# A change to a kernel

A Trainium2 kernel in raw Bass. Each change is traced through the code before it is run; then its result is given, and at the end why.

## The inputs

The reference program's inputs, by name, type and shape:

~~~text
x: float32 [8, 256, 128]
ctx_768: float32 [8, 256, 96]
L0_xattn_W_Q: float32 [128, 128]
L0_xattn_W_K: float32 [96, 128]
L0_xattn_W_V: float32 [96, 128]
L0_xattn_W_O: float32 [128, 128]
L0_xattn_ln_lat_g: float32 [128]
L0_xattn_ln_lat_b: float32 [128]
L0_xattn_ln_in_g: float32 [96]
L0_xattn_ln_in_b: float32 [96]
L0_ffn_W_r: float32 [128, 128]
L0_ffn_W_k: float32 [128, 128]
L0_ffn_W_v: float32 [128, 128]
L0_ffn_mu_r: float32 [128]
L0_ffn_mu_k: float32 [128]
L1_xattn_Wq: float32 [128, 128]
L1_xattn_bq: float32 [128]
L1_xattn_Wk: float32 [96, 128]
L1_xattn_bk: float32 [128]
L1_xattn_Wv: float32 [96, 128]
L1_xattn_bv: float32 [128]
L1_xattn_W1: float32 [128, 256]
L1_xattn_b1: float32 [256]
L1_xattn_W2: float32 [256, 128]
L1_xattn_b2: float32 [128]
L1_ffn_router_w: float32 [8, 128]
L1_ffn_w_gate: float32 [8, 256, 128]
L1_ffn_w_up: float32 [8, 256, 128]
L1_ffn_w_down: float32 [8, 128, 256]
L2_xattn_Wq: float32 [128, 128]
L2_xattn_bq: float32 [128]
L2_xattn_Wk: float32 [96, 128]
L2_xattn_bk: float32 [128]
L2_xattn_Wv: float32 [96, 128]
L2_xattn_bv: float32 [128]
L2_xattn_Wo: float32 [128, 128]
L2_xattn_bo: float32 [128]
L2_ffn_ln_g: float32 [128]
L2_ffn_ln_b: float32 [128]
L2_ffn_rW: float32 [128, 8]
L2_ffn_rb: float32 [8]
L2_ffn_W1: float32 [8, 128, 256]
L2_ffn_b1: float32 [8, 256]
L2_ffn_W2: float32 [8, 256, 128]
L2_ffn_b2: float32 [8, 128]
L3_xattn_ln1_g: float32 [128]
L3_xattn_ln1_b: float32 [128]
L3_xattn_ln2_g: float32 [96]
L3_xattn_ln2_b: float32 [96]
L3_xattn_Wq: float32 [128, 128]
L3_xattn_bq: float32 [128]
L3_xattn_Wk: float32 [96, 128]
L3_xattn_bk: float32 [128]
L3_xattn_Wv: float32 [96, 128]
L3_xattn_bv: float32 [128]
L3_xattn_Wo: float32 [128, 128]
L3_xattn_bo: float32 [128]
L3_ffn_gate_w: float32 [8, 128]
L3_ffn_w1: float32 [8, 128, 128]
L3_ffn_w2: float32 [8, 128, 128]
L3_ffn_w3: float32 [8, 128, 128]
L3_ffn_w1s: float32 [1, 128, 128]
L3_ffn_w2s: float32 [1, 128, 128]
L3_ffn_w3s: float32 [1, 128, 128]
~~~

## The kernel

This version passes the check below. Parts that the changes do not touch are left out, as marked.

~~~python
from contextlib import ExitStack
import math
import concourse.bass as bass
from concourse import mybir
import numpy as np
F32 = mybir.dt.float32
BF16 = mybir.dt.bfloat16
I32 = mybir.dt.int32
ALU = mybir.AluOpType
ACT = mybir.ActivationFunctionType
AX = mybir.AxisListType.X
P = 128
B = 8
T = 256
D = 128
C = 96
NT = B * T // P
EPS = 1e-5
NBLK = 4
BLK = B * T // NBLK
BT = BLK // P
E = 8
HEADS = {"att0": 8, "att1": 16, "att2": 8}
SLOTS = {
    "att0": [(0, 0), (0, 1), (1, 0), (1, 1), (0, 2), (2, 0)],
    "att1": [(0, 0), (0, 1), (1, 0), (1, 1), (0, 2), (2, 0), (1, 2), (2, 1), (2, 2)],
    "att2": [(0, 0), (0, 1), (1, 0), (1, 1), (0, 2), (2, 0)],
}
TWO_ONES = float(np.array([0x3F803F80], np.uint32).view(np.float32)[0])
MAXROW = 96
PACKS = {
    "consts": [("ident", 128), ("index", 8), ("upper", 128), ("iota", 128), ("earlier", 64), ("fulls", 8)],
    "att0": [("wq", 128), ("wk", 128), ("wv", 128), ("xg", 1), ("xb", 1), ("cg", 1), ("cb", 1), ("wo", 128)],
    "ffn0": [("wr", 128), ("wk", 128), ("wv", 128), ("mur", 1), ("muk", 1)],
    "att1": [("wq", 128), ("wk", 128), ("wv", 128), ("bq", 1), ("bk", 1), ("bv", 256),
             ("w1", 256), ("b1", 2), ("w2", 256), ("bo", 128)],
    "moe1": [("router", 8), ("experts", 6144)],
    "att2": [("wq", 128), ("wk", 128), ("wv", 128), ("bq", 1), ("bk", 1), ("bv", 128), ("wo", 128), ("bo", 128)],
    "moe2": [("router", 8), ("rb", 8), ("xg", 1), ("xb", 1), ("w1", 2048), ("b1", 16), ("w2", 2048), ("b2", 128)],
    "att3": [("wq", 128), ("wk", 128), ("wv", 128), ("bq", 1), ("bk", 1), ("bv", 128), ("wo", 128), ("bo", 128),
             ("xg", 1), ("xb", 1), ("cg", 1), ("cb", 1)],
    "moe3": [("router", 8), ("w1", 9 * 128), ("w3", 9 * 128), ("w2", 9 * 128)],
}
STAGES = [s for s in PACKS if s != "consts"]
ATT = ("att0", "att1", "att2")
FLOWS = {"att0": ("att0", "att1"), "att2": ("att2",)}
EARLY = ("att2", 0)
EARLY_BEATS = [(), (), (), (0, 1), (2, 3), (4, 5), (6,), (7,)]
MOE = ("moe1", "moe2", "moe3")
SORTED = ("moe1",)
EXPERT = {"moe1": 768}
PARTS = 2
FIRST_PART = 5
PART = (range(0, 2 * FIRST_PART), range(2 * FIRST_PART, NT))
NORMED = (range(0, 8), range(8, 10), range(10, NT))
CHUNKS = ((0, 1, 2, 3), (4, 5, 6, 7), (8, 9), (10, 11, 12, 13), (14, 15))
FIRST_CHUNK = 3
def part_tiles(g):
    return E + (2 * P * len(PART[g]) - E) // P
PART_AT = (0, part_tiles(0))
TILES = (part_tiles(0), part_tiles(1))
ALL_TILES = sum(TILES)
AHEAD = 6
ALONE = (PART_AT[1] - 1, PART_AT[1])
KEPT = 4
BACK = 16
SORT_STEPS = {"stats": ((-1, 6), (0, 3)), "rstd": ((-1, 7), (0, 4)), "norm": ((-1, 9), (0, 7)), "logits": (0, 12),
              "top": (1, 1), "exp": (1, 1), "first": (1, 2), "second": (1, 3), "mark": (1, 3), "rank": (1, 7),
              "place": (1, 4), "weigh": (1, 5), "load": (2, 6)}
TURN_STEPS = ((-1, 11), (-1, 13), (0, 10))
SEND_STEPS = ((1, 4, range(0, 5)), (2, 4, range(5, 10)))
ZERO_STEPS = range(-14, -2)
ZEROINGS = len(ZERO_STEPS) + 1
SORT_BEATS = {"norm": (-1, 0), "turn": (0, 1), "logits": 2, "top": 3, "exp": 3, "first": (4, 5), "second": (6, 7),
              "mark": 7, "rank": 7, "place": (8, 9, 11), "weigh": 10}
# ... lines 76 to 81 stand in the diff
GROUP = 4
STRIP = P // GROUP
REGIONS = 2
COL_BEAT = {8: 3, 16: 6}
GROUP_LAG = 5
VALUE_BEAT = 4
NORM_BEAT = {8: 4, 16: 7}
PLACE_BEAT = {8: 5, 16: 7}
MIX_BEATS = {"stats": (5, 5), "rstd": (6, 6), "norm": (7, 10), "turn": (3, 5), "turned": (4, 6), "rk": (6, 10), "gate": (7, 11),
             "gated": (5, 6), "mixed": (6, 7)}
CHAIN = ("turn", "finish", "turn_o", "ot", "proj", "hid", "proj2", "residual")
CHAIN_BEATS = {8: (1, 2, 4, 5, 6, None, None, 7), 16: (1, 2, 4, 5, 6, 7, 9, 10)}
H = HEADS
PER_BATCH = {s: (1, 8) for s in ATT}
PER_MIX = {"ffn0": (1, 8)}
ALL_ATT = {s: (1, 8) for s in (*ATT, "att3")}
AT_ONCE = ("moe1", "moe2", "att3", "moe3")
GROUPS = {s: PART if s in SORTED else (range(0, NT - BT), range(NT - BT, NT)) for s in ("moe1", "moe2", "att3", "moe3")}
ROUTE_STEPS = {"moe1": 41, "moe2": 21, "moe3": 17}
NORM_GROUPS = {s: (len(NORMED), 1) if s in SORTED else (2, 1) for s in AT_ONCE}
CHUNKED = {s: (len(CHUNKS), 1) for s in SORTED}
EVENTS = {
    "stats_taken": {**PER_BATCH, **NORM_GROUPS},
    "moments_ready": {**PER_BATCH, **NORM_GROUPS},
    "var_ready": {**PER_BATCH, **NORM_GROUPS},
    "rstd_ready": {**PER_BATCH, **NORM_GROUPS},
    "z_ready": {**PER_BATCH, **{s: (4, 1) for s in AT_ONCE}, **CHUNKED},
    "zt_psum": {**PER_BATCH, **{s: (4, 1) for s in AT_ONCE}, **CHUNKED, "att3": (8, 1)},
    "zt_ready": {**PER_BATCH, **{s: (4, 1) for s in AT_ONCE}, **CHUNKED, "att3": (8, 1)},
    "x_plus": {"moe2": (2, 1)},
    "x_updated": {**ALL_ATT, "moe2": (8, 4), "moe3": (1, 4)},
    "joined": {s: (NT, 1) for s in SORTED},
    "qk_psum": ALL_ATT,
    "v_psum": ALL_ATT,
    "qk_ready": ALL_ATT,
    "v_ready": ALL_ATT,
    "o_ready": ALL_ATT,
    "ot_psum": ALL_ATT,
    "ot_ready": ALL_ATT,
    "proj_psum": ALL_ATT,
    "xb_ready": {s: (1, 8) for s in ("att1", "att2", "att3")},
    "qk0_ready": PER_BATCH, "qkrest_ready": PER_BATCH, "qk1_ready": PER_BATCH, "qk2_ready": PER_BATCH,
    "rows_psum": {s: (H[s], 8) for s in ATT},
    "max_done": {s: (H[s], 8) for s in ATT},
    "max_split": {s: (3, 8) for s in ATT},
    "max_ready": PER_BATCH,
    "maxt_psum": PER_BATCH,
    "maxt_ready": PER_BATCH,
    "cols_psum": {s: (H[s], 8) for s in ATT},
    "exp_ready": {s: (H[s], 8) for s in ATT},
    "av_done": {s: (H[s] // GROUP, 8) for s in ATT},
    "nd_ready": {s: (REGIONS, 8) for s in ATT},
    "nd_psum": PER_BATCH,
    "den_read": PER_BATCH,
    "hid_psum": {"att1": (1, 8)},
    "hid_ready": {"att1": (1, 8)},
    "mix_stats_taken": PER_MIX,
    "mix_moments_ready": PER_MIX,
    "mix_var_ready": PER_MIX,
    "mix_rstd_ready": PER_MIX,
    "mix_z_ready": PER_MIX,
    "mix_zt_psum": PER_MIX,
    "mix_zt_ready": PER_MIX,
    "mix_scaled": {"ffn0": (2, 1)},
# ... lines 146 to 158 left out
    "pt_ready": {"att3": (1, 8)},
    "pv_psum": {"att3": (1, 8)},
    "logits_psum": {s: (2, 1) for s in MOE},
    "route_steps": {s: (2 * n, 1) for s, n in ROUTE_STEPS.items()},
    "route_exp_in": {s: (2, 1) for s in MOE},
    "route_exp": {s: (2, 1) for s in MOE},
    "weights_ready": {s: (2, 1) for s in MOE},
    "wt_psum": {s: (4, 1) for s in ("moe2", "moe3")},
    "wt_ready": {s: (4, 1) for s in ("moe2", "moe3")},
    "bias_psum": {"moe2": (4, 1)},
    "bias_added": {"moe2": (4, 1)},
    "up_psum": {"moe1": (ALL_TILES, 1), "moe2": (16, 4), "moe3": (9, 4)},
    "gate_done": {"moe1": (ALL_TILES, 1), "moe3": (9, 4)},
    "h_ready": {"moe1": (ALL_TILES, 1), "moe2": (16, 4), "moe3": (9, 4)},
    "y_psum": {"moe1": (ALL_TILES, 1), "moe2": (8, 4), "moe3": (9, 4)},
    "picked": {s: (PARTS, 1) for s in SORTED},
    "ranks_psum": {s: (PARTS, 1) for s in SORTED},
    "placed_ready": {s: (PARTS, 1) for s in SORTED},
    "experts_ready": {s: (PARTS, 1) for s in SORTED},
    "taken_psum": {s: (ALL_TILES, 1) for s in SORTED},
    "taken_ready": {s: (ALL_TILES, 1) for s in SORTED},
    "ht_psum": {s: (ALL_TILES, 1) for s in SORTED},
    "ht_ready": {s: (ALL_TILES, 1) for s in SORTED},
    "y_ready": {s: (ALL_TILES, 1) for s in SORTED},
    "zs_ready": {"moe3": (8, 4)},
}
class Counts:
    def __init__(self):
        self.base = {}
        for name, stages in EVENTS.items():
            total = 0
            for s in STAGES:
                self.base[name, s] = total
                per, steps = stages.get(s, (0, 0))
                total += per * steps
    def done(self, name, stage, b, k=None):
        if stage == "att1" and isinstance(b, int) and b < 0:
            stage, b = "att0", b + B
        per, steps = EVENTS[name][stage]
        base = self.base[name, stage]
        k = per - 1 if k is None else k
        if isinstance(b, int):
            if b < 0 or (b == 0 and k < 0 and stage != "att1"):
                return base
            if b >= steps:
                return base + per * steps
        return b * per + (base + k + 1)
def build(nc, args, out):
    counts = Counts()
    done = counts.done
    with ExitStack() as ctx:
        def sb(name, shape, dt=F32):
            return ctx.enter_context(nc.sbuf_tensor(name, shape, dt))
        sem = {name: ctx.enter_context(nc.semaphore(name)) for name in EVENTS}
        loaded = {name: ctx.enter_context(nc.semaphore(f"loaded_{name}"))
                  for name in (*PACKS, "x0", "ctx0", "x", "ctx", "ctxt")}
        stack_in = [ctx.enter_context(nc.semaphore(f"stack_in{i}")) for i in range(3)]
        maxrow_in = [ctx.enter_context(nc.semaphore(f"maxrow_in{i}")) for i in range(3)]
        const_ready = ctx.enter_context(nc.semaphore("const_ready"))
        maxrow_ones = ctx.enter_context(nc.semaphore("maxrow_ones"))
        rows_padded = ctx.enter_context(nc.semaphore("rows_padded"))
        values_padded = ctx.enter_context(nc.semaphore("values_padded"))
        wt_out = ctx.enter_context(nc.semaphore("wt_out"))
        scale_in = [ctx.enter_context(nc.semaphore(f"scale_in{i}")) for i in range(2)]
        stored = ctx.enter_context(nc.semaphore("stored"))
        zeros_made = ctx.enter_context(nc.semaphore("zeros_made"))
        zeros_out = ctx.enter_context(nc.semaphore("zeros_out"))
        sent = [ctx.enter_context(nc.semaphore(f"sent{i}")) for i in range(PARTS)]
        taken_in = [ctx.enter_context(nc.semaphore(f"taken_in{i}")) for i in range(AHEAD)]
        y_out = [ctx.enter_context(nc.semaphore(f"y_out{i}")) for i in range(KEPT)]
        back_in = [ctx.enter_context(nc.semaphore(f"back_in{i}")) for i in range(BACK)]
        x_sb = sb("x_sb", [P, NT, D])
        ctx_sb = sb("ctx_sb", [P, NT, C])
        ctxt_sb = sb("ctxt_sb", [C, B * T])
        cols = {s: sum(n for _, n in PACKS[s]) for s in PACKS}
        pack = {s: sb(f"pack_{s}", [P, cols[s]]) for s in PACKS if s not in MOE}
        moe_pack = sb("pack_moe", [P, max(cols[s] for s in MOE)])
        for s in MOE:
            pack[s] = moe_pack
        def par(stage, name, rows=P):
            at = 0
            for n, w in PACKS[stage]:
                if n == name:
                    return pack[stage][0:rows, at:at + w]
                at += w
            raise KeyError(name)
        ident = par("consts", "ident")
        ident16 = sb("ident16", [P, P], BF16)
        upper16 = sb("upper16", [P, P], BF16)
        ones16 = sb("ones16", [P, P], BF16)
        index8 = par("consts", "index")
        stats = sb("stats", [P, NT, 6])
        moments = sb("moments", [P, NT, 2])
        var_eps = sb("var_eps", [P, 2, NT])
        rstd = sb("rstd", [P, 2, NT])
        neghalf = sb("neghalf", [P, 2, NT])
        z = sb("z", [P, NT, D])
        zt = sb("zt", [P, B, 1 + T])
        ct = sb("ct", [C, 2, T])
        qk = sb("qk", [P, 2, T])
        qk_rest = sb("qk_rest", [P, 2, T])
        qk_parts = sb("qk_parts", [P, 6, T], BF16)
        values = {n: sb(f"values{n}", [P, 3, 2, n, STRIP]) for n in (8, 16)}
        stack = [sb(f"stack{i}", [P, 16, 2, T], BF16) for i in range(3)]
        negmax_of = [sb(f"negmax{i}", [P, 2, 16]) for i in range(2)]
        negmax = negmax_of[0]
        negmax_rest = sb("negmax_rest", [P, 2, 16])
        negmax_parts = sb("negmax_parts", [P, 2, 48], BF16)
        maxt = sb("maxt", [48, T], BF16)
        exps = sb("exps", [P, RING, 2 * T])
        nd = sb("nd", [P, REGIONS, T])
        rden = sb("rden", [P, 2, 16])
        o = sb("o", [P, 2, D])
        ot = sb("ot", [P, T])
        hid = sb("hid", [P, 2, T])
        xb = sb("xb", [P, 2, D])
        lg = sb("lg", [P, NT, E])
        rt = [sb(f"rt{i}", [P, NT, E]) for i in range(3)]
        rs = [sb(f"rs{i}", [P, NT]) for i in range(4)]
        weights = sb("weights", [P, NT, E])
        late8 = sb("late8", [P, BACK, P])
        wt = late8[0:E, :, :].rearrange("p n d -> p (n d)")
        back = late8
        gated = sb("gated", [P, 2, BLK])
        ht = sb("ht", [P, 2, 2, BLK])
        late = stack[0][:, :, :, :].rearrange("p h a t -> p (h a t)").bitcast(F32).rearrange("p (n t) -> p n t", t=BLK)
        scale_sb, zs = late[:, 0:2, :], late[:, 2:4, :]
        def flat(tile, at, *shape, bits=32):
            words = tile.rearrange("p h a t -> p (h a t)")[:, 2 * at:]
            n = math.prod(shape)
            words = words[:, 0:2 * n].bitcast(F32) if bits == 32 else words[:, 0:n]
            if len(shape) == 2:
                return words.rearrange("p (a b) -> p a b", a=shape[0])
            return words.rearrange("p (a b c) -> p a b c", a=shape[0], b=shape[1]) if len(shape) == 3 else words
        def lists_of(s):
# ... lines 294 to 297 left out
        placed = sb("placed", [P, 2, NT], I32)
        share = sb("share", [P, 2, NT])
# ... lines 300 to 321 left out
        gathered = [nc.dram_tensor(f"gathered_{g}", (TILES[g] * P, D), F32, kind="Internal").ap() for g in range(PARTS)]
        averaged = {(s, g): nc.dram_tensor(f"outputs_{s}_{g}", (TILES[g] * P, D), F32, kind="Internal").ap()
                    for s in SORTED for g in range(PARTS)}
        ps = ctx.enter_context(nc.psum_tensor("ps", [P, 8, 512], F32))
# ... lines 326 to 333 left out
        def max_chain(link):
            return lambda s: [row_beats(s)[-1] + MAX_CHAIN[H[s]]["split turn copy".split().index(link)]]
        def head_number(s, a, u):
            return B * sum(H[t] for t in ATT[:ATT.index(s)]) + a * H[s] + u
# ... lines 338 to 343 left out
        def buf(s, b):
            return (B * ATT.index(s) + b) % 3
# ... lines 346 to 360 left out
        def due(flow, step, u, role, beats):
            tail, total = step[0], B * len(FLOWS[flow])
            lag, at = "pmad".index(role), 0
# ... lines 364 to 376 left out
        def chain(link):
            def beats(s):
                k = CHAIN_BEATS[H[s]][CHAIN.index(link)]
                return [] if k is None or (s != "att1" and link in ("hid", "proj2")) else [region_beats(s)[-1] + k - H[s]]
            return beats
        def region_beats(s):
            per = H[s] // GROUP // REGIONS
            return [k + 1 for k in group_beats(s)[per - 1::per]]
        def mix_step(flow, g):
            return [b if flow == "att0" and valid(b) else None for b in (g - 4, g - 5, g - 6)]
        def logits_at(s, tiles):
            if s in SORTED:
                first = GROUPS[s][0 if tiles[0] in GROUPS[s][0] else 1][0]
                return ps[:, SIDE, (tiles[0] - first) * E:(tiles[-1] + 1 - first) * E]
            bank = SIDE if tiles[0] in GROUPS[s][1] else 1 if s == "moe3" else 5
            return ps[:, bank, tiles[0] * E:(tiles[-1] + 1) * E]
        def turn_bank(s, i):
            if s in SORTED:
                return (TURN, TURN, TURN, 5, 6)[i]
            return (0, 1, 0, 6)[i] if s in MOE else (6, SIDE, 6, 6)[i]
        def chunks_of(s):
            return CHUNKS if s in SORTED else tuple(range(4 * i, 4 * i + 4) for i in range(4))
        def last_chunk(s, g):
            return [i for i, chunk in enumerate(chunks_of(s)) if chunk[-1] <= GROUPS[s][g][-1]][-1]
        def qk_bank(s, p):
            return 6 if s == EARLY[0] and p <= 1 else TURN
        def turn_event(s, i):
            return 4 if s == "att3" and i == 3 else i
        def context_event(i):
            return 4 + i if i else 3
        def wt_bank(s, i):
            return (2, 3, SIDE, SIDE)[i] if s == "moe3" else SIDE
        def mix_at(what, heads):
            return MIX_BEATS[what][heads == 16]
        def batch_before(s, b, back):
            n = B * ATT.index(s) + b - back
            return (ATT[n // B], n % B) if n >= 0 else None
        def valid(b):
            return 0 <= b < B
        def wait(eng, name, stage, b, k=None):
            value = done(name, stage, b, k)
            if isinstance(value, int) and value <= 0:
                return
            eng.wait_ge(sem[name], value)
        def before(stage):
            names = [s for s in STAGES if s != "ffn0"]
            return names[names.index(stage) - 1] if names.index(stage) else None
        def after(stage):
            return STAGES[STAGES.index(stage) + 1]
        def wait_x(eng, stage):
            prev = before(stage)
            if prev:
                eng.wait_ge(sem["x_updated"], done("x_updated", prev, 99))
        def uses(s, b):
            return [st for st in ATT for i in range(B)
                    if buf(st, i) == buf(s, b) and (ATT.index(st), i) <= (ATT.index(s), b)]
        def stack_total(s, b):
            return sum(16 * len(SLOTS[st]) for st in uses(s, b))
        def ranks_at(s, g):
            n = len(GROUPS[s][g])
            return ps[:, (0, 5)[g], 0:(n + 1) * E].rearrange("p (n e) -> p n e", e=E)
        def part_of(j):
            return int(j >= PART_AT[1])
        def serial(s, j):
            return SORTED.index(s) * ALL_TILES + j
        def ring(s, j, n):
            return serial(s, j) % n, 16 * (serial(s, j) // n + 1)
        def arrival(s, j):
            head = j if j in ALONE or j % 2 == 0 else j - 1
            same = [k for k in range(head + 1) if (k in ALONE or k % 2 == 0) and k % AHEAD == head % AHEAD]
            return head % AHEAD, 16 * len(same)
        def fetched(s, t, k):
            n = (SORTED.index(s) * NT + t) * 2 + k
            return n % BACK, 16 * (n // BACK + 1)
        def wait_outputs(eng, s, g):
            for j in range(PART_AT[g] + TILES[g] - KEPT, PART_AT[g] + TILES[g]):
                i, landed = ring(s, j, KEPT)
                eng.wait_ge(y_out[i], landed)
        def sort_at(what, tail, u):
            return SORT_STEPS[what] == (tail, u)
        def maxrow_total(s, b):
            return 16 * len(uses(s, b))
        block = ctx.enter_context(nc.Block())
        @block.sync
        def _(sp):
            xin = args["x"].rearrange("(n p) d -> p n d", p=P)
            cin = args["ctx"].rearrange("(n p) d -> p n d", p=P)
            sp.dma_start(x_sb[:, 0:2, :], xin[:, 0:2, :]).then_inc(loaded["x0"], 16)
            sp.dma_start(ctx_sb[:, 0:2, :], cin[:, 0:2, :]).then_inc(loaded["ctx0"], 16)
            for s in ("consts", "att0"):
                sp.dma_start(pack[s][:, :], args[s]).then_inc(loaded[s], 16)
            sp.dma_start(x_sb[:, 2:, :], xin[:, 2:, :]).then_inc(loaded["x"], 16)
            sp.dma_start(ctx_sb[:, 2:, :], cin[:, 2:, :]).then_inc(loaded["ctx"], 16)
            for s in ("ffn0", "att1"):
                sp.dma_start(pack[s][:, :], args[s]).then_inc(loaded[s], 16)
            sp.dma_start(ctxt_sb[:, :], args["ctxt"]).then_inc(loaded["ctxt"], 16)
            for s in ("moe1", "att2", "att3"):
                sp.dma_start(pack[s][:, 0:cols[s]], args[s]).then_inc(loaded[s], 16)
            def load_tile(s, j):
                g, (i, landed) = part_of(j), ring(s, j, AHEAD)
                if j == PART_AT[g]:
                    sp.wait_ge(sent[g], 16 * 2 * len(GROUPS[s][g]) * (SORTED.index(s) + 1))
                n = 1 if j in ALONE else 2
                if j not in ALONE and j % 2:
                    return
                if j + n > AHEAD:
                    wait(sp, "taken_psum", s, 0, j + n - 1 - AHEAD)
                at = (j - PART_AT[g]) * P
                sp.dma_start(taken[:, i:i + n, :], gathered[g][at:at + n * P, :].rearrange("(n p) d -> p n d", p=P))\
                    .then_inc(taken_in[i], 16)
            def clear_rows(n):
                count = ALL_TILES // len(ZERO_STEPS) + 1
                for g in range(PARTS):
                    lo, hi = max(n * count, PART_AT[g]), min((n + 1) * count, PART_AT[g] + TILES[g])
                    if lo < hi:
                        sp.wait_ge(zeros_made, 1)
                        at = slice((lo - PART_AT[g]) * P, (hi - PART_AT[g]) * P)
                        sp.dma_start(gathered[g][at, :].rearrange("(n p) d -> p n d", p=P),
                                     y_kept[:, 0:1, :].to_broadcast([P, hi - lo, P])).then_inc(zeros_out, 16)
            def store_output(s, j):
                i, landed = ring(s, j, KEPT)
                wait(sp, "y_ready", s, 0, j)
                at = (j - PART_AT[part_of(j)]) * P
                sp.dma_start(averaged[s, part_of(j)][at:at + P, :], y_kept[:, i, :])\
                    .then_inc(y_out[i], 16)
            for flow in FLOWS:
                if flow == "att2":
                    for j in range(ALL_TILES + AHEAD):
                        if j < ALL_TILES:
                            load_tile("moe1", j)
                        if j >= AHEAD:
                            store_output("moe1", j - AHEAD)
                for g, heads, (s, p), (sm, m), (sa, a), (sd, d), (sn, n) in steps_of(flow):
                    if valid(p):
                        nh, dh, i = H[s], D // H[s], buf(s, p)
                        if s == "att1" and p < 3:
                            sp.wait_ge(rows_padded, p + 1)
                        if (s, p) == EARLY:
                            wait(sp, "experts_ready", "moe1", 0)
                        wait(sp, "cols_psum", s, p - 3)
                        for j, (qa, kc) in enumerate(SLOTS[s]):
                            if j == 0:
                                wait(sp, "qk0_ready", s, p)
                            if j == 1:
                                wait(sp, "qk1_ready", s, p)
                            if j == 4:
                                wait(sp, "qk2_ready", s, p)
                            n = len(SLOTS[s])
                            sp.dma_start(stack[i][j:j + n * (dh - 1) + 1:n, 0:nh, :, :],
                                         qk_parts[:, qa:3 + kc + 1:3 + kc - qa, :]).then_inc(stack_in[i], 16)
                    if flow == "att0" and g in ZERO_STEPS:
                        clear_rows(g - ZERO_STEPS[0])
                    if (s, p) == EARLY:
                        wait(sp, "y_psum", "moe1", 0)
                        sp.dma_start(pack["moe2"][:, 0:cols["moe2"]], args["moe2"]).then_inc(loaded["moe2"], 16)
                    if valid(m):
                        wait(sp, "maxt_ready", sm, m)
                        wait(sp, "cols_psum", sm, m - 3)
                        i = buf(sm, m)
                        sp.dma_start(stack[i][MAXROW:MAXROW + 3, 0:H[sm], 0, :], maxt[0:3 * H[sm], :])\
                            .then_inc(maxrow_in[i], 16)
            sp.wait_ge(sem["x_updated"], done("x_updated", "moe2", 99))
            sp.dma_start(pack["moe3"][:, 0:cols["moe3"]], args["moe3"]).then_inc(loaded["moe3"], 16)
            def spread(first, last):
                at = slice(first * BLK, (last + 1) * BLK)
                wait(sp, "wt_ready", "moe3", 0, last)
                sp.dma_start(scratch[:, at], wt[:, at]).then_inc(wt_out, 16)
            spread(0, NBLK - 2)
            sp.wait_ge(wt_out, 16)
            def store(blk):
                wait(sp, "x_updated", "moe3", blk)
                sp.dma_start(out.rearrange("(n p) d -> p n d", p=P)[:, blk * BT:(blk + 1) * BT, :],
                             x_sb[:, blk * BT:(blk + 1) * BT, :]).then_inc(stored, 16)
            for blk in range(NBLK):
                if blk == 1:
                    spread(NBLK - 1, NBLK - 1)
                if blk == NBLK - 1:
                    sp.wait_ge(wt_out, 32)
                for e in range(E):
                    n = blk * E + e
                    if n >= 2:
                        wait(sp, "zs_ready", "moe3", (n - 2) // E, (n - 2) % E)
                    src = scratch[e:e + 1, blk * BLK:(blk + 1) * BLK].broadcast_to([P, BLK])
                    sp.dma_start(scale_sb[:, n % 2, :], src).then_inc(scale_in[n % 2], 16)
# ... lines 561 to 563 left out
            sp.wait_ge(stored, 16 * NBLK)
        @block.vector
        def _(dve):
# ... lines 567 to 574 left out
            def take_stats(s, n, context):
                if n < 2 and s == "att0":
                    dve.wait_ge(loaded["x" if n else "x0"], 16)
                    dve.wait_ge(loaded["ctx" if n else "ctx0"], 16)
# ... lines 579 to 606 left out
            def stats_all(s, g, tiles):
                if tiles[-1] == NT - 1:
# ... lines 609 to 632 left out
            def plus_norm(s, g):
                tiles = GROUPS[s][g]
# ... lines 635 to 680 left out
            def beat(flow, step, u):
# ... lines 682 to 698 left out
                if valid(p) and u == 1:
                    wait(dve, "qk_ready", s, p)
                    if total + tail > 0 or flow == "att2":
                        prev_s, prev_b = (s, p - 1) if p else (ATT[ATT.index(s) - 1], B - 1)
# ... lines 703 to 718 left out
                if nxt in SORTED:
# ... lines 720 to 738 left out
                elif tail == 1 and u == 6:
                    stats_all(nxt, 0, GROUPS[nxt][0])
                elif tail == 2 and u == 1:
                    apply_all(nxt, 0, GROUPS[nxt][0])
# ... lines 743 to 791 left out
            def single_head():
                s = "att3"
                dve.wait_ge(loaded[s], 16)
                stats_all(s, 1, GROUPS[s][1])
                apply_all(s, 1, GROUPS[s][1])
                for step in range(B + 2):
# ... lines 798 to 803 left out
                    if step >= 3 and 2 * (step - 3) in GROUPS["moe3"][0]:
# ... lines 805 to 809 left out
                    if step == B:
                        moments_all("moe3", 0, GROUPS["moe3"][0])
# ... lines 812 to 833 left out
                    if step == B:
                        apply_all("moe3", 0, GROUPS["moe3"][0])
# ... lines 836 to 838 left out
            def router_of(s, g):
                ts = slice(GROUPS[s][g][0], GROUPS[s][g][-1] + 1)
                n = len(GROUPS[s][g])
# ... lines 842 to 850 left out
            def route_logits(s, g):
                chain, over, idx, lgg, rtg, rsg, wg = router_of(s, g)
                lp = logits_at(s, GROUPS[s][g]).rearrange("p (n e) -> p n e", e=E)
                wait(dve, "logits_psum", s, 0, g)
                if s == "moe2":
                    rb = par(s, "rb").unsqueeze(1).to_broadcast([P, len(GROUPS[s][g]), E])
# ... lines 857 to 879 left out
            def route_weights(s, g):
# ... lines 881 to 892 left out
                assert s in SORTED or steps_taken[s] == (g + 1) * ROUTE_STEPS[s]
                assert s in SORTED or all(steps_taken[t] == 2 * ROUTE_STEPS[t] for t in SORTED), steps_taken
                wait(dve, "weights_ready", s, 0, g)
            def mark_picks(s, g):
# ... lines 897 to 899 left out
                n = len(GROUPS[s][g])
# ... lines 901 to 903 left out
            def place_tokens(s, g, part):
                chain, over, idx, e_all, rtg, rsg, wg = router_of(s, g)
                tiles, at = GROUPS[s][g], lists_of(s)
# ... lines 907 to 939 left out
            def join_outputs(s, t):
                for k in range(2):
                    n, landed = fetched(s, t, k)
                    dve.wait_ge(back_in[n], landed)
# ... lines 944 to 948 left out
            def beside_tile(s, j):
                at = SORT_BEATS
                if j in at["norm"]:
                    apply_all(s, len(NORMED) - 1, CHUNKS[FIRST_CHUNK + at["norm"].index(j)])
                if j == at["top"]:
                    route_logits(s, 1)
                if j in at["first"]:
                    route_pick(s, 1, (0,), at["first"].index(j))
                if j in at["second"]:
                    route_pick(s, 1, (1,), at["second"].index(j))
# ... lines 959 to 962 left out
                if j in at["place"]:
                    place_tokens(s, 1, at["place"].index(j))
                if j in JOIN_TILES:
                    join_outputs(s, JOIN_TILES.index(j))
                if j in EARLY_TILES:
                    beside_last_tiles(EARLY_TILES.index(j))
# ... lines 969 to 977 left out
            def sorted_tiles(s):
                for j in range(-2, ALL_TILES + 1):
# ... lines 980 to 985 left out
                    if 0 <= j - 1:
                        i, landed = ring(s, j - 1, KEPT)
                        dve.wait_ge(sem["y_psum"], done("y_psum", s, 0, j - 1))
                        if landed > 16:
                            dve.wait_ge(y_out[i], landed - 16)
# ... lines 991 to 1025 left out
            def block_of(s, blk, first=False, final=False):
                for e in range(E):
# ... lines 1028 to 1037 left out
                    if final and s == "moe2" and e == 1:
                        stats_all("att3", 0, GROUPS["att3"][0])
                    if final and s == "moe2" and e == 3:
                        apply_all("att3", 0, GROUPS["att3"][0])
            def experts(s):
                dve.wait_ge(loaded[s], 16)
                if s in SORTED:
# ... lines 1045 to 1050 left out
                stats_all(s, 1, GROUPS[s][1])
                apply_all(s, 1, GROUPS[s][1])
# ... lines 1053 to 1091 left out
        def _(pool):
# ... lines 1093 to 1151 left out
                            last = pool.memset(to[:, :, i, :, at:at + 1], 1.0)
                last.then_inc(values_padded, 1)
            def attention(flow):
                first = FLOWS[flow][0]
                nxt = after(FLOWS[flow][-1])
                make_rstd(first, 0, first == "att0") if (first, 0) != EARLY else None
                pad_values() if first == "att0" else None
                total = B * len(FLOWS[flow])
                for tail, heads, (s, p), (sm, m), (sa, a), (sd, d), (sn, n) in steps_of(flow):
                    f, f1, f2 = mix_step(flow, tail + total)
                    if valid(d) and d == 0:
                        pool.wait_ge(loaded[sd], 16)
                    for u in range(heads):
                        if u == 0 and valid(n):
                            make_rstd(sn, n, sn == "att0")
                        if u == mix_at("rstd", heads) and f is not None:
                            wait(pool, "mix_moments_ready", "ffn0", f)
                            wait(pool, "mix_z_ready", "ffn0", f - 1)
                            pool.tensor_scalar(mix_var[:, :], mix_moments[:, :, 1], 1.0, EPS, ALU.mult, ALU.add)\
                                .then_inc(sem["mix_var_ready"], 1)
                            wait(pool, "mix_var_ready", "ffn0", f)
                            pool.tensor_tensor(mix_rstd[:, :], mix_var[:, :], neghalf[:, 0, 0:2], ALU.pow)\
                                .then_inc(sem["mix_rstd_ready"], 1)
                        if u == 1 and valid(p):
                            wait(pool, "qk0_ready", s, p)
                            pool.tensor_tensor(qk_rest[:, :, :], qk[:, :, :], qk_parts[:, 0:6:3, :], ALU.subtract)\
                                .then_inc(sem["qkrest_ready"], 1)
                        if u == 2 and valid(p):
                            wait(pool, "qkrest_ready", s, p)
                            pool.tensor_copy(qk_parts[:, 1:6:3, :], qk_rest[:, :, :]).then_inc(sem["qk1_ready"], 1)
                            wait(pool, "qk1_ready", s, p)
                            pool.tensor_tensor(qk_parts[:, 2:6:3, :], qk_rest[:, :, :], qk_parts[:, 1:6:3, :],
                                               ALU.subtract).then_inc(sem["qk2_ready"], 1)
                        if u == 3 and valid(d) and sd != "att0":
                            add_bias(sd, d)
                        for i in range(len(NORMED) - 1) if nxt in SORTED else ():
                            if (tail, u) == SORT_STEPS["rstd"][i]:
                                make_rstd_all(nxt, i, NORMED[i])
                        for at_tail, at_beat, tiles in SEND_STEPS if nxt in SORTED else ():
                            if (tail, u) == (at_tail, at_beat):
                                send_rows(nxt, 0, tiles)
                        b = total + tail + 3
                        if flow == EARLY[0] and u in (3, 7) and valid(b) and b >= FETCHED_EARLY:
                            for k in range(2):
                                fetch_output("moe1", 2 * b + u // 4, k)
                        if u == 5 and valid(p) and s == "att1" and p < 3:
                            wait(pool, "cols_psum", s, p - 3)
                            pool.memset(stack[buf(s, p)][0:MAXROW, 0:8, 1, :].bitcast(F32), 0.0).then_inc(rows_padded, 1)
                        for st, b, _ in due(flow, (tail, heads), u, "m", max_chain("split")):
                            split_max(st, b)
                        if u == mix_at("mixed", heads) and f2 is not None:
                            wait(pool, "gated", "ffn0", f2)
                            xs = x_sb[:, 2 * f2:2 * f2 + 2, :]
                            pool.tensor_tensor(xs, xs, gv.rearrange("p (t c) -> p t c", t=2), ALU.add)\
                                .then_inc(sem["mixed"], 1)
                    if tail == 1 and nxt not in SORTED:
                        make_rstd_all(nxt, 0, GROUPS[nxt][0])
                    if f1 is not None:
                        wait(pool, "gate_ready", "ffn0", f1)
                        wait(pool, "val_psum", "ffn0", f1 - 1)
                        pool.tensor_tensor(kact, krelu, krelu, ALU.mult).then_inc(sem["kact_ready"], 1)
            def send_rows(s, g, tiles):
                if tiles[0] == GROUPS[s][g][0]:
                    pool.wait_ge(zeros_out, 16 * ZEROINGS) if s == SORTED[0] and g == 0 else None
# ... lines 1216 to 1221 stand in the diff
                g = int(t in GROUPS[s][1])
                if t == GROUPS[s][g][0] and k == 0:
                    wait_outputs(pool, s, g)
                n, landed = fetched(s, t, k)
# ... lines 1226 to 1231 stand in the diff
                make_rstd_all(s, len(NORMED) - 1, NORMED[-1])
                send_rows(s, 1, GROUPS[s][1])
                for t in range(2 * FETCHED_EARLY):
                    for k in range(2):
                        fetch_output(s, t, k)
                    if t == 5:
                        make_rstd(EARLY[0], 0, False)
            for s in STAGES:
                if s in FLOWS:
                    attention(s)
                if s in ("ffn0", *ATT):
                    continue
                pool.wait_ge(loaded[s], 16)
                if s in SORTED:
                    sorted_tiles(s)
                    continue
                if s == "att3":
                    make_rstd_all(s, 0, GROUPS[s][0])
                make_rstd_all(s, 1, GROUPS[s][1])
                if s == "att3":
                    for d in range(B):
                        if d == B - 2:
                            make_rstd_all("moe3", 0, GROUPS["moe3"][0])
                        add_bias(s, d)
        @block.scalar
        def _(act):
            act.wait_ge(const_ready, 1)
            def copy_turned(s, p):
                wait(act, "zt_psum", s, p)
                wait(act, "qk_psum", s, p - 1)
                dst = zt[:, 0, 1:1 + T]
                if s == "att0":
                    wait(act, "v_psum", s, p - 1)
                    nc.scalar.activation(dst, ps[:, TURN, 0:T], ACT.Identity, bias=par(s, "xb"), scale=par(s, "xg"))
                    last = nc.scalar.activation(ct[:, 0, :], ps[0:C, TURN, T:2 * T], ACT.Identity, bias=par(s, "cb", C),
                                                scale=par(s, "cg", C))
                else:
                    last = nc.scalar.activation(dst, ps[:, qk_bank(s, p), 0:T], ACT.Copy)
                last.then_inc(sem["zt_ready"], 1)
            def copy_all(s, chunks=range(4)):
                if chunks[0] == 0:
                    act.wait_ge(loaded[s], 16)
                for i in chunks:
                    wait(act, "zt_psum", s, 0, turn_event(s, i))
                    wait(act, "qk_psum", before(s), 99) if s in MOE else None
                    chunk = chunks_of(s)[i]
                    dst = zt[:, chunk[0] // 2:chunk[-1] // 2 + 1, 1:1 + T]
                    src = ps[:, turn_bank(s, i), 0:len(chunk) * P].rearrange("p (b t) -> p b t", t=T)
                    if s in ("moe2", "att3"):
                        last = nc.scalar.activation(dst, src, ACT.Identity, bias=par(s, "xb"), scale=par(s, "xg"))
                    else:
                        last = nc.scalar.activation(dst, src, ACT.Copy)
                    last.then_inc(sem["zt_ready"], 1)
            def fill_stacks(i):
                rows = stack[i][64:MAXROW, 8:16, :, :].rearrange("p h a t -> p (h a t)").bitcast(F32)
                nc.scalar.activation(rows, zt[64:MAXROW, 0, 0:1].to_broadcast([MAXROW - 64, 8 * T]), ACT.Copy)
                fill_ones(i)
            def fill_ones(i):
                ones = stack[i][MAXROW:MAXROW + 3, :, 1, :].bitcast(F32)
                half = neghalf[MAXROW:MAXROW + 3, 0, 0:1].unsqueeze(2).to_broadcast([3, 16, T // 2])
                nc.scalar.activation(ones, half, ACT.Copy, scale=-2.0 * TWO_ONES).then_inc(maxrow_ones, 1)
            def beat(flow, step, u):
                tail, heads, (s, p), (sm, m), (sa, a), (sd, d), (sn, n) = step
                total, nxt = B * len(FLOWS[flow]), after(FLOWS[flow][-1])
                f, f1, f2 = mix_step(flow, tail + total)
                if nxt in SORTED:
                    if (tail, u) in TURN_STEPS:
                        copy_all(nxt, [TURN_STEPS.index((tail, u))])
# ... lines 1300 to 1377 left out
            def copy_max(s, m):
                wait(act, "maxt_psum", s, m)
                if (s, m) != ("att0", 0):
                    prev_s, prev_b = (s, m - 1) if m else (ATT[ATT.index(s) - 1], B - 1)
# ... lines 1382 to 1385 left out
            def route_exp(s, g):
                ts = slice(GROUPS[s][g][0], GROUPS[s][g][-1] + 1)
# ... lines 1388 to 1458 left out
            def sorted_tiles(s):
                for j in range(-2, ALL_TILES):
# ... lines 1461 to 1473 left out
                    if j in SORT_BEATS["turn"]:
                        copy_all(s, [FIRST_CHUNK + SORT_BEATS["turn"].index(j)])
                    if j == SORT_BEATS["exp"]:
                        route_exp(s, 1)
                    if j in EARLY_TILES:
                        beside_last_tiles(EARLY_TILES.index(j))
# ... lines 1480 to 1506 left out
            for s in STAGES:
# ... lines 1508 to 1514 left out
                elif s in SORTED:
# ... lines 1516 to 1519 left out
        def _(pe):
# ... lines 1521 to 1529 left out
            def turn_all(s, chunks=range(4)):
                for i in chunks:
                    wait(pe, "z_ready", s, 0, i)
                    if i == 2 and s not in SORTED:
                        wait(pe, "zt_ready", s, 0, 0)
                    if s in SORTED and 0 < i < FIRST_CHUNK:
# ... lines 1536 to 1539 left out
            def logits(s, g):
                pe.wait_ge(loaded[s], 16)
                wait(pe, "zt_ready", s, 0, last_chunk(s, g))
                for t in GROUPS[s][g]:
# ... lines 1544 to 1633 left out
            def turn_averages(s, d):
                wait(pe, "nd_ready", s, d)
                wait(pe, "x_updated", s, d - 1) if d or before(s) not in SORTED else None
# ... lines 1637 to 1641 left out
            def beat(flow, step, u):
# ... lines 1643 to 1724 left out
                if nxt in SORTED:
                    if (tail, u) in TURN_STEPS:
                        wait(pe, "qk_ready", FLOWS[flow][-1], 99)
                        wait(pe, "hid_ready", FLOWS[flow][-1], B - 5 + (tail == 0))
                        turn_all(nxt, [TURN_STEPS.index((tail, u))])
# ... lines 1730 to 1845 left out
            def rank_tokens(s, g):
                n = len(GROUPS[s][g])
# ... lines 1848 to 1862 left out
            def sorted_tiles(s):
                for j in range(-2, ALL_TILES + 2):
                    if 0 <= j + 2 < ALL_TILES:
                        i = ring(s, j + 2, AHEAD)[0]
                        head, landed = arrival(s, j + 2)
                        pe.wait_ge(taken_in[head], landed)
# ... lines 1869 to 1892 left out
                    if j in SORT_BEATS["turn"]:
                        turn_all(s, [FIRST_CHUNK + SORT_BEATS["turn"].index(j)])
# ... lines 1895 to 1898 left out
                    if j in EARLY_TILES:
                        beside_last_tiles(EARLY_TILES.index(j))
# ... lines 1901 to 1956 left out
            for s in STAGES:
# ... lines 1958 to 1960 left out
                if before(s) in SORTED:
# ... lines 1962 to 1968 left out
                elif s in SORTED:
# ... lines 1970 to 1972 left out
def columns(inputs):
# ... lines 1974 to 1995 left out
    got["consts"] = {"ident": np.eye(P, dtype=np.float32), "index": row(np.arange(E, dtype=np.float32) - E),
# ... lines 1997 to 2029 left out
        at = 0
# ... lines 2031 to 2036 left out
def kernel(**inputs):
# ... lines 2038 to 2040 left out
    ctx = np.asarray(inputs["ctx_768"]).reshape(B * T, C)
    arrays = {"x": x.reshape(B * T, D), "ctx": ctx, "ctxt": ctx.T, **columns(inputs)}
# ... lines 2043 to 2050 left out
~~~

## The check

Each version is built for the chip and then run in the instruction-level simulator with its race detector on. The run must end, and the outputs must be finite and agree with the reference within bounds. A version can fail by a data race, a semaphore race, a deadlock, NaN or inf, wrong values, a read of memory that it has not written, or a refusal by the build. The simulator fills memory that was never written with NaN and refuses most reads of bytes that still belong to an earlier tile. The race detector takes semaphore waits and drains, with what follows from them, as order. Queue order serves between TensorE's matmuls and transposes, except in the row-tile case below; on another engine it does not order a compute instruction's write after an earlier compute instruction's read, whatever the distance. It also counts as data races, when nothing orders them, two engines on one PSUM bank and 32-partition quadrant, reads included; two matmuls from different row tiles of one tiling mode into one bank and quadrant; and two Pool instructions in which different Q7 cores both read or both write the same 16 partitions, the cores being counted from each operand's start partition. A wait on an engine's compute instruction covers its earlier compute instructions. Most reads of SBUF or PSUM bytes last written under another tensor's name are refused, padding included.

## Change 1, to the kernel above

~~~diff
--- before.py
+++ after.py
@@ -76,6 +76,7 @@
 EARLY_TILES = (34, 35, 37, 38, 40, 41, 43, 45)
 JOIN_TILES = (32, 33, 35, 36, 38, 39, 41, 42)
 FETCHED_EARLY = 4
+IN_FLIGHT = 2
 ROW_BEATS = {8: [1, 2, 3, 4, 4, 5, 5, 6], 16: [1 + u for u in range(16)]}
 MAX_CHAIN = {8: (0, 2, 2), 16: (0, 3, 3)}
 RING = 8
@@ -1216,6 +1217,9 @@
                     wait(pool, "placed_ready", s, 0, g)
                 for t in tiles:
                     for k in range(2):
+                        n = 2 * (t - GROUPS[s][g][0]) + k
+                        if n >= IN_FLIGHT:
+                            pool.wait_ge(sent[g], 16 * (n - IN_FLIGHT + 1))
                         at = bass.IndirectOffsetOnAxis(ap=placed[:, k, t:t + 1], axis=0)
                         pool.indirect_dma_start(gathered[g], at, z[:, t, :], None).then_inc(sent[g], 16)
             def fetch_output(s, t, k):
@@ -1226,6 +1230,10 @@
                 if landed > 16:
                     at = 2 * (t - BACK // 2) + k
                     wait(pool, "joined", s, 0, at // 2)
+                at = 2 * t + k - IN_FLIGHT
+                if at >= 0:
+                    m, arrived = fetched(s, at // 2, at % 2)
+                    pool.wait_ge(back_in[m], arrived)
                 at = bass.IndirectOffsetOnAxis(ap=placed[:, k, t:t + 1], axis=0)
                 pool.indirect_dma_start(back[:, n, :], None, averaged[s, g], at).then_inc(back_in[n], 16)
             def sorted_tiles(s):
~~~

### Trace

1. The diff, hunk by hunk.
   - Hunk 1 adds the host constant `IN_FLIGHT = 2`. No memory is touched.
   - Hunk 2, in `send_rows` on Pool, sets `n = 2 * (t - GROUPS[s][g][0]) + k`. From n = 2 on it adds a wait on `sent[g]` before each scatter into `gathered[g]`.
   - Hunk 3, in `fetch_output` on Pool, adds a wait on `back_in[m]` for the fetch two places earlier, before a gather into `back[:, n, :]`.

2. Names and operands.
   - In hunk 2, `n` is a Python integer, and the printed rest of the loop does not use it.
   - In hunk 3, the slot `n` from `n, landed = fetched(s, t, k)` is kept. `at` is reused as an integer and then overwritten by the `IndirectOffsetOnAxis` before the DMA.
   - No new tensor or semaphore is made, so no space is used. A Pool `wait_ge` on an existing semaphore is an instruction this queue already issues.

3. Hunk 3 values. `fetched` gives index (2t + k), slot index % 16 and target 16 * (index // 16 + 1).
   - t = 0: `at` is -2 and -1, so there is no wait.
   - t = 1, k = 0: `at` = 0, so slot 0 must reach 16.
   - t = 9, k = 0: index 18, `at` = 16, so slot 0 must reach 32.
   - t = 15, k = 1: index 31, `at` = 29, so slot 13 must reach 32.

4. Can a `back_in` wait be met by another increment? Slot 0 gets its second increment from index 16. That DMA is issued only after `wait(pool, "joined", s, 0, at // 2)` with `at` = 0. The join itself begins with `dve.wait_ge(back_in[n], landed)`, so the first fetch has landed by then. Each slot semaphore therefore has one DMA in flight, and its target is exactly the sum of all increments issued so far. Nothing later on the slot can be issued ahead of the wait, because Pool issues in order. This closes.

5. Could hunk 3 stall for ever? Each awaited fetch was issued earlier on the same queue, either in `sorted_tiles` (t = 0 to 7) or from `attention` at `b >= FETCHED_EARLY`, which is t = 8 onward. It depends on nothing that Pool has still to do. No cycle arises here.

6. Hunk 2 values for group 0, tiles 0 to 9. `SEND_STEPS` calls `send_rows` with range(0, 5) and then range(5, 10).
   - n = 0 and n = 1 are issued with no wait. Both carry `.then_inc(sent[g], 16)` on `sent[0]`.
   - n = 2 waits for `sent[0] >= 16`.
   - n = 10, the second call's first, waits for 144 with 160 in increments issued.
   - n = 19 waits for 288 with 304 issued.
   Group 1 starts at tile 10, so n runs 0 to 11 on `sent[1]` and the last wait is for 160 with 176 issued.

7. Does the value 16 at n = 2 identify scatter 0? Scatters 0 and 1 are both outstanding, and together they bring 32 to the one semaphore. The Trainium skill, on DMA, says that a DMA's engines finish independently, each adding to the count. When two DMAs in flight share a semaphore, a threshold can pass before the earlier one has landed. So 16 may come from scatter 1 alone, or from a mix of both. Between them Pool executes no wait that orders their completions, and both being on its queue gives no completion order.

8. Does the same ambiguity persist? At n = 3 the target is 32 and the increments issued total 48. The wait before it guaranteed only 16 of unidentified origin. Each later threshold is likewise one DMA below the issued sum. The printed older use of `sent` is different: `sp.wait_ge(sent[g], 16 * 2 * len(GROUPS[s][g]) * ...)` asks for 320 or 192, the whole sum, which only all increments can make. `taken_in`, `y_out` and `back_in` use one semaphore per slot, and `spread` waits for 16 before the second `wt_out` DMA. None of these is a partial wait over two outstanding DMAs.

9. Does data suffer? The scatters read `z` and `placed` and write rows of `gathered[g]`. The tile loads still wait for the full total, so the values read later do not rest on the new thresholds. A hang does not follow either, since every awaited count is reached by scatters already issued.

10. Weighing. Hunk 3 holds through its per-slot semaphores. Hunk 2 puts a wait for 16 on a semaphore with two unordered DMAs outstanding, on every schedule, first at n = 2 of group 0. The check names a wait that different increments can meet as a failure. The forecast is a semaphore race on `sent[0]`, with numerics otherwise unharmed.

Verdict before the run: it fails with a semaphore race (chance of passing: 6 in 100).

### Result

The version failed with a semaphore race.

~~~text
SemaphoreRace: Pool (I-4224) waits for semaphore $213 sent0 >= 16, which can be met by Pool (I-4218) (incremented it to 16) and also by Pool (I-4221) (incremented it to 32): on hardware the wait may pass after either.
~~~

## Trying a fix

Step 7 found this fault: the wait for `sent0` >= 16 at I-4224 is scatter 2's, and I-4218 and I-4221 are scatters 0 and 1. For this limit of two, each scatter in flight gets its own semaphore, so `sent` goes by slot, and the tile load must wait for every slot.

~~~diff
--- before.py
+++ after.py
@@ -225,5 +225,5 @@
         zeros_made = ctx.enter_context(nc.semaphore("zeros_made"))
         zeros_out = ctx.enter_context(nc.semaphore("zeros_out"))
-        sent = [ctx.enter_context(nc.semaphore(f"sent{i}")) for i in range(PARTS)]
+        sent = [ctx.enter_context(nc.semaphore(f"sent{i}")) for i in range(IN_FLIGHT)]
         taken_in = [ctx.enter_context(nc.semaphore(f"taken_in{i}")) for i in range(AHEAD)]
         y_out = [ctx.enter_context(nc.semaphore(f"y_out{i}")) for i in range(KEPT)]
@@ -477,5 +477,7 @@
                 g, (i, landed) = part_of(j), ring(s, j, AHEAD)
                 if j == PART_AT[g]:
-                    sp.wait_ge(sent[g], 16 * 2 * len(GROUPS[s][g]) * (SORTED.index(s) + 1))
+                    total = 2 * (SORTED.index(s) * NT + GROUPS[s][g][-1] + 1)
+                    for m in range(IN_FLIGHT):
+                        sp.wait_ge(sent[m], 16 * ((total - 1 - m) // IN_FLIGHT + 1))
                 n = 1 if j in ALONE else 2
                 if j not in ALONE and j % 2:
@@ -1218,9 +1220,9 @@
                 for t in tiles:
                     for k in range(2):
-                        n = 2 * (t - GROUPS[s][g][0]) + k
+                        n = 2 * (SORTED.index(s) * NT + t) + k
                         if n >= IN_FLIGHT:
-                            pool.wait_ge(sent[g], 16 * (n - IN_FLIGHT + 1))
+                            pool.wait_ge(sent[n % IN_FLIGHT], 16 * (n // IN_FLIGHT))
                         at = bass.IndirectOffsetOnAxis(ap=placed[:, k, t:t + 1], axis=0)
-                        pool.indirect_dma_start(gathered[g], at, z[:, t, :], None).then_inc(sent[g], 16)
+                        pool.indirect_dma_start(gathered[g], at, z[:, t, :], None).then_inc(sent[n % IN_FLIGHT], 16)
             def fetch_output(s, t, k):
                 g = int(t in GROUPS[s][1])
~~~

Scatter n waits for scatter n - 2 on the same semaphore, so only one increment is outstanding there. The loads wait for both slots, at 160 for part 0 and 256 for part 1; part 1's increments come after part 0's last ones on each slot. The semaphore count stays at two. The remaining risk is a left-out line that waits on `sent[g]`, or a second fault hidden behind this one. Chance of passing: 88 in 100.

The patched version passed the check.

The run confirms the patch; it was not run on a chip. It cures the fault and keeps the limit of two scatters in flight. The limit now also runs across the parts: tile 10's scatters wait for tile 9's. The pass also covers the third hunk's `back_in` waits, though no run tested that hunk alone. The forecast's doubt about a left-out line that waits on `sent[g]` did not come true.

## Why change 1 failed

The rule that decides is that a wait for at least a count must not be met by an increment ordered neither after the wait nor after the increments it counted. The Trainium skill, on DMA, supports it: DMAs in flight that share a semaphore fill each other's count. Before the change, the only printed wait on `sent[g]` was `load_tile`'s, for the whole sum, so the scatters could finish in any order.

On a chip no value appears to rest on the short counts (not run): the failing version's `load_tile` still waits for the whole sum, 320 or 192, before reading `gathered`. The wait only throttles, and at n = 2 would merely let a third scatter start with two part-finished.

The trace in hindsight. The forecast was right, and by the true cause; step 7 decided it. Recounted and right: 144 of 160 at n = 10, 288 of 304 at n = 19, 160 of 176 in the second group, 32 of 48 at n = 3, and the `fetched` targets of step 3. Step 8 has one false phrase: "`spread` waits for 16". Inside `spread` the wait is on `wt_ready`; `sp.wait_ge(wt_out, 16)` stands after the first call. That leaves its conclusion intact. The patched version keeps the `back_in` waits of the third hunk and passes, which agrees with steps 4 and 5. Step 9's view that values are unharmed was not run.

To carry over. When a change adds a throttling wait on a semaphore shared by several outstanding DMAs, compare the threshold with the sum of the increments that can arrive before the wait passes. A smaller threshold is safe only where each increment that it leaves out is ordered after the wait or after the increments that it counts. One semaphore per in-flight slot gives this where each DMA on a slot is issued only after the slot's previous one has landed.
